# A change to a kernel

A Trainium2 kernel in Tile for eight cores. Each change is traced through the code before it is run; then its result is given, and at the end why.

## The inputs

From the reference program:

~~~python
kernel_name = 'mk_prb_d1_jaxref_r8_56cd9b'
~~~

The reference program's inputs, by name, type and shape, before any split over the cores:

~~~text
L0_attn_query: bfloat16 [16, 512, 128]
L0_attn_W_qkv: bfloat16 [384, 128]
L0_attn_b_qkv: bfloat16 [384]
L0_attn_W_out: bfloat16 [128, 128]
L0_attn_b_out: bfloat16 [128]
L0_attn_quantum_weights: bfloat16 [4, 8, 8]
L0_attn_photonic_phases: bfloat16 [16, 128]
L0_attn_entanglement_gates: bfloat16 [3, 8, 4]
L0_attn_superposition_logits: bfloat16 [4]
L0_ffn_Wg: bfloat16 [128, 8]
L0_ffn_W1: bfloat16 [8, 128, 512]
L0_ffn_b1: bfloat16 [8, 512]
L0_ffn_W2: bfloat16 [8, 512, 128]
L0_ffn_b2: bfloat16 [8, 128]
~~~

## The kernel

This version passes the check below. Parts that the changes do not touch are left out, as marked.

~~~python
import math
import concourse.bass as bass
import concourse.tile as tile
from concourse import mybir
from concourse.libnrt import PhysicalAddress, get_dma_mask_from_physical, logical_to_physical_core_id
from concourse.masks import make_identity
F32 = mybir.dt.float32
BF16 = mybir.dt.bfloat16
U16 = mybir.dt.uint16
I32 = mybir.dt.int32
AF = mybir.ActivationFunctionType
OP = mybir.AluOpType
AX = mybir.AxisListType
PI = math.pi
def input_shard_spec():
    return {"L0_attn_query": (("core_a", "core_b", "hbm"), None, None)}
def kernel(tc: tile.TileContext, ins: dict, outs: list) -> None:
    nc = tc.nc
    v, s, g, t, sy = nc.vector, nc.scalar, nc.gpsimd, nc.tensor, nc.sync
    ins = {k: h[:] for k, h in ins.items()}
    x = ins["L0_attn_query"].flatten_outer_dims()
    out = outs[0][:].flatten_outer_dims()
    with (
        tc.tile_pool(name="con", bufs=1) as con,
        tc.tile_pool(name="wk", bufs=2) as wk,
        tc.tile_pool(name="hp", bufs=2, space=bass.MemoryType.PSUM) as hp,
        tc.tile_pool(name="fp", bufs=2, space=bass.MemoryType.PSUM) as fp,
        tc.tile_pool(name="ap", bufs=4, space=bass.MemoryType.PSUM) as ap,
    ):
        def C(shape, dt, name, tag=None):
            return con.tile(shape, dt, name=name, tag=tag or name)
        idf = C([128, 128], F32, "idf")
        make_identity(nc, idf[:])
        idb = C([128, 128], BF16, "idb")
# ... lines 35 to 54 left out
        b1 = C([8, 512], BF16, "b1")
        sy.dma_start(out=b1[:], in_=ins["L0_ffn_b1"])
        b2 = C([64, 128], BF16, "b2")
        b2i = ins["L0_ffn_b2"]
        sy.dma_start(out=b2[:], in_=bass.AP(b2i.tensor, b2i.offset, [[128, 8], [0, 8], [1, 128]]))
        sl = C([128, 4], BF16, "sl")
        sy.dma_start(out=sl[:], in_=ins["L0_attn_superposition_logits"].partition_broadcast(128))
        wout = C([128, 128], BF16, "wout")
        sy.dma_start(out=wout[:], in_=ins["L0_attn_W_out"])
        bo = C([1, 128], BF16, "bo")
        sy.dma_start(out=bo[:], in_=ins["L0_attn_b_out"].unsqueeze(0))
        w1 = C([128, 8, 512], BF16, "w1")
        w1d = ins["L0_ffn_W1"].rearrange("e c h -> c e h")
        w2 = C([128, 8, 4, 128], BF16, "w2")
        w2d = ins["L0_ffn_W2"].rearrange("e (p b) c -> p e b c", b=4)
        for e in range(0, 8, 2):
            sy.dma_start(out=w1[:, e:e + 2, :], in_=w1d[:, e:e + 2, :])
# ... lines 72 to 77 left out
        v.memset(eps[:], 1e-5)
        ones = C([1, 128], BF16, "ones")
        g.memset(ones[:], 1.0)
        qbd = C([128, 2, 4, 8, 128], BF16, "qbd")
        mg = C([128, 4], F32, "mg")
        v.tensor_reduce(out=mg[:], in_=idf[:].rearrange("p (a g d) -> p g a d", a=2, g=4), axis=AX.XY, op=OP.add)
        mq = C([128, 8], F32, "mq")
        v.tensor_reduce(out=mq[:], in_=idf[:].rearrange("p (h q j) -> p q h j", h=2, q=8), axis=AX.XY, op=OP.add)
        md = C([128, 8], F32, "md")
        v.tensor_reduce(out=md[:], in_=idf[:].rearrange("p (q d) -> p q d", q=8), axis=AX.X, op=OP.add)
        def rsqrt(dst, a, n, its=2):
            yy = wk.tile([128, n], F32, name="yy", tag="yy%d" % n, bufs=1)
            v.tensor_scalar(dst.bitcast(I32), a.bitcast(I32), 1, None, OP.logical_shift_right)
            v.tensor_scalar(dst.bitcast(I32), dst.bitcast(I32), -1.0, 1597463007.0, OP.mult, OP.add)
            for _ in range(its):
                v.tensor_tensor(yy[:], dst, dst, OP.mult)
                v.scalar_tensor_tensor(yy[:], yy[:], -0.5, a, OP.mult, OP.mult)
                v.scalar_tensor_tensor(dst, yy[:], 1.5, dst, OP.add, OP.mult)
# ... lines 96 to 107 left out
        xn = C([128, 8, 128], F32, "xn")
# ... lines 109 to 113 left out
        wqkT = C([128, 256], BF16, "wqkT")
        wvT = C([128, 128], F32, "wvT")
        wps = ap.tile([128, 3, 128], BF16, name="wps", tag="a")
# ... lines 117 to 122 left out
        b1p = hp.tile([128, 4, 8], BF16, name="b1p", tag="h")
# ... lines 124 to 133 left out
        xg16 = xT16[:].rearrange("c (p g) -> c g p", g=8)
        for hh in range(2):
            xp = ap.tile([128, 4, 128], F32, name="xp", tag="a")
# ... lines 137 to 164 left out
        MG = 12582912.0
# ... lines 166 to 168 left out
        PIF = 3.1415925
        v.tensor_scalar(ang[:], ang[:], PIF, -PIF, OP.min, OP.max)
        T = C([128, 91], F32, "T")
        with tc.issue_after(xci.ins):
            sin = s.activation(T[:], ang[:], AF.Sin)
        lam = C([128, 2, 3, 7], F32, "lam")
        v.tensor_scalar(lam[:].rearrange("p a b c -> p (a b c)"), T[:, 44:86], math.sqrt(2.0), -1.0, OP.mult, OP.add)
        le0 = C([128, 2, 7], F32, "le0")
        v.tensor_tensor(le0[:], lam[:, :, 0, :], T[:, 0:14].rearrange("p (c i) -> p c i", c=2), OP.mult)
        Td = T[:, 20:44].rearrange("p (k c h) -> p k c h", k=2, c=2)
        nsd = C([128, 2, 6], F32, "nsd")
        v.tensor_scalar_mul(nsd[:], Td[:, :, 1, :], -1.0)
        kap = C([128, 4], F32, "kap")
        v.tensor_tensor(kap[:], T[:, 87:91], T[:, 87:91], OP.mult)
        v.tensor_scalar(kap[:], kap[:], -0.0225, 0.0625, OP.mult, OP.add)
        dr = C([128, 47, 128], BF16, "dr", "D9")
        dg = dr[:, 0:20]
        for h in range(6):
            for j, col in enumerate((Td[:, 0, 0, h:h + 1], Td[:, 0, 1, h:h + 1], nsd[:, 0, h:h + 1])):
                g.tensor_scalar(dg[:, j * 6 + h, :], idb[:], col, 1.0, OP.mult, OP.mult)
        for c in range(2):
            g.tensor_scalar(dg[:, 18 + c, :], idb[:], T[:, 14 + c:15 + c], 1.0, OP.mult, OP.mult)
        P2 = C([128, 2, 64], BF16, "P2")
        for c in range(2):
            v.tensor_tensor(P2[:, c], idb[:, 0:64], idb[:, 64:128], OP.add)
        cf = C([128, 27, 2], F32, "cf")
        v.tensor_copy(cf[:, 0:6, :].rearrange("p h c -> p c h"), Td[:, 1])
        v.tensor_copy(cf[:, 6:12, 0], nsd[:, 1])
        v.tensor_copy(cf[:, 6:12, 1], Td[:, 1, 0])
        v.tensor_copy(cf[:, 12:14, :], T[:, 16:20].rearrange("p (k c) -> p k c", c=2))
        for m in (0, 6):
            v.tensor_tensor(cf[:, 14 + m:20 + m, :].rearrange("p h c -> p c h"), cf[:, m:m + 6, :].rearrange("p h c -> p c h"),
                            lam[:, :, 2, 0:6], OP.mult)
        v.tensor_tensor(cf[:, 26, :], cf[:, 12, :], lam[:, :, 2, 6], OP.mult)
        rt = dr[:, 20:47]
        rt4 = rt.rearrange("p m (c x) -> p m c x", c=2)
        for eng, m0, m1 in ((v, 14, 27), (g, 0, 14)):
            eng.tensor_tensor(rt4[:, m0:m1], P2[:].unsqueeze(1).to_broadcast([128, m1 - m0, 2, 64]),
                              cf[:, m0:m1, :].unsqueeze(3).to_broadcast([128, m1 - m0, 2, 64]), OP.mult)
        swp = C([128, 128], BF16, "swp")
        v.tensor_copy(swp[:, 0:64], idb[:, 64:128])
        v.tensor_scalar_mul(swp[:, 64:128], idb[:, 0:64], -1.0)
        qk16 = C([128, 16, 8, 16], BF16, "qk16", "Q4")
        sq = C([128, 8, 256], F32, "sq", "S16")
        ss = C([128, 8, 16], F32, "ss")
        nr = C([128, 8, 16], F32, "nr")
        pjs = []
        for pr in range(4):
            pj = ap.tile([128, 2, 256], F32, name="pj", tag="a")
            pjs.append(pj)
            t.matmul(pj[:], ones[:], bq[:, 0:256].unsqueeze(1).to_broadcast([1, 2, 256]), start=True, stop=False)
            for bb in range(2):
                t.matmul(pj[:, bb, :], xg16[:, pr * 2 + bb], wqkT[:], start=False, stop=(bb == 1))
            s.activation(sq[:, pr * 2:pr * 2 + 2, :], pj[:], AF.Square)
            ssr = v.tensor_reduce(out=ss[:, pr * 2:pr * 2 + 2, :],
                            in_=sq[:, pr * 2:pr * 2 + 2, :].rearrange("p b (h d) -> p b h d", d=16), axis=AX.X, op=OP.add)
        tmp = C([128, 8, 1024], BF16, "tmp")
        gate, last = [sin], [sin]
        def experts():
            def second(n, e, hT):
                fo = fp.tile([128, 512], F32, name="fo", tag="f")
                for hb in range(4):
                    t.matmul(fo[:], w2[:, e, hb, :], hT[:, hb, :], start=(hb == 0), stop=(hb == 3))
                v.tensor_tensor(tmp[:, e, n * 512:n * 512 + 512], fo[:], cwB[:, e, n * 512:n * 512 + 512], OP.mult)
            prev = None
            for n in range(2):
                for e in range(8):
                    w1r = w1[:, e, :].rearrange("c (p b) -> c b p", b=4)
                    hT = wk.tile([128, 4, 512], BF16, name="hT", bufs=3)
                    with tc.issue_after(gate[0].ins):
                        for hb in range(4):
                            hps = hp.tile([128, 512], F32, name="hps", tag="h")
                            t.matmul(hps[:], w1r[:, hb, :], xT16[:, n * 512:n * 512 + 512], start=True, stop=True)
                            last[0] = s.activation(hT[:, hb, :], hps[:], AF.Gelu, bias=b1t[:, hb, e:e + 1])
                    if prev:
                        second(*prev)
                    prev = (n, e, hT)
                    yield
            second(*prev)
        ffn = experts()
        def pump(n=1):
            for _ in range(n):
                next(ffn, None)
        pump()
        gps = fp.tile([128, 8, 8], F32, name="gps", tag="f")
        for q in range(8):
            t.matmul(gps[:, q, :], xT32[:, q * 128:q * 128 + 128], wg[:], start=True, stop=True)
        vn = C([128, 8, 128], F32, "vn")
        sqv = C([128, 8, 128], F32, "sqv")
        ssv = C([128, 8, 8], F32, "ssv")
        nrv = C([128, 8, 8], F32, "nrv")
        for hh in range(2):
            pv = fp.tile([128, 4, 128], F32, name="pv", tag="f")
            t.matmul(pv[:], ones[:], bq[:, 256:384].unsqueeze(1).to_broadcast([1, 4, 128]), start=True, stop=False)
            for b in range(4):
                t.matmul(pv[:, b, :], xg32[:, hh * 4 + b], wvT[:], start=False, stop=(b == 3))
            s.copy(vn[:, hh * 4:hh * 4 + 4, :], pv[:])
            s.activation(sqv[:, hh * 4:hh * 4 + 4, :], pv[:], AF.Square)
        ssf = ss[:].rearrange("p a b -> p (a b)")
        v.tensor_scalar_max(ssf, ssf, 1e-24)
        rsqrt(nr[:].rearrange("p a b -> p (a b)"), ssf, 128)
        for pr in range(4):
            qkm = v.tensor_tensor(qk16[:, :, pr * 2:pr * 2 + 2, :].rearrange("p h b d -> p b h d"),
                            pjs[pr][:].rearrange("p b (h d) -> p b h d", d=16),
                            nr[:, pr * 2:pr * 2 + 2, :].unsqueeze(3).to_broadcast([128, 2, 16, 16]), OP.mult)
        with tc.issue_after(qkm.ins):
            gs = C([128, 8, 8], F32, "gs")
            v.tensor_copy(gs[:], gps[:])
            m1 = C([128, 8], F32, "m1")
            m2 = C([128, 8], F32, "m2")
            v.tensor_reduce(out=m1[:], in_=gs[:], axis=AX.X, op=OP.max)
            eq = C([128, 8, 8], F32, "eq")
            v.tensor_tensor(eq[:], gs[:], m1[:].unsqueeze(2).to_broadcast([128, 8, 8]), OP.is_equal)
            v.scalar_tensor_tensor(gs[:], eq[:], -1e30, gs[:], OP.mult, OP.add)
            v.tensor_reduce(out=m2[:], in_=gs[:], axis=AX.X, op=OP.max)
            eq2 = C([128, 8, 8], F32, "eq2")
            v.tensor_tensor(eq2[:], gs[:], m2[:].unsqueeze(2).to_broadcast([128, 8, 8]), OP.is_equal)
            v.tensor_tensor(m1[:], m1[:], m2[:], OP.subtract)
            s.activation(m1[:], m1[:], AF.Tanh, scale=0.5)
# ... lines 288 to 290 left out
            cwq = cw[:].rearrange("p e q -> p q e")
            v.tensor_tensor(eq[:], eq[:], m1[:].unsqueeze(2).to_broadcast([128, 8, 8]), OP.mult)
            v.tensor_tensor(eq2[:], eq2[:], m2[:].unsqueeze(2).to_broadcast([128, 8, 8]), OP.mult)
            cwi = v.tensor_tensor(cwq, eq[:], eq2[:], OP.add)
            cwp = fp.tile([64, 128], F32, name="cwp", tag="f")
            t.transpose(cwp[:], cw[:].rearrange("p e q -> p (e q)"), idf[:])
            cwT = C([64, 128], BF16, "cwT")
            s.copy(cwT[:], cwp[:])
            cwd = tc.dram_tile([64, 128], BF16, name="cwd")
            sy.dma_start(out=cwd[:, :], in_=cwT[:])
            cwB = C([128, 8, 1024], BF16, "cwB", "S16")
            for e in range(0, 8, 2):
                sy.dma_start(out=cwB[:, e:e + 2].rearrange("p e m -> p (e m)"),
                             in_=cwd[e * 8:e * 8 + 16, :].rearrange("a b -> (a b)").partition_broadcast(128))
        with tc.issue_after(cwi.ins):
            for hh in range(2):
                v.tensor_reduce(out=ssv[:, hh * 4:hh * 4 + 4, :],
                                in_=sqv[:, hh * 4:hh * 4 + 4, :].rearrange("p b (h d) -> p b h d", d=16), axis=AX.X, op=OP.add)
            ssvf = ssv[:].rearrange("p a b -> p (a b)")
            v.tensor_scalar_max(ssvf, ssvf, 1e-24)
            rsqrt(nrv[:].rearrange("p a b -> p (a b)"), ssvf, 64)
        X = C([128, 8, 2, 128], BF16, "X", "xn")
        X2 = C([128, 7, 256], BF16, "X2")
        for hh in range(2):
            xp2 = ap.tile([128, 4, 2, 128], BF16, name="xp2", tag="a")
            for h4 in range(4):
                h = hh * 4 + h4
                for w in range(2):
                    t.transpose(xp2[:, h4, w, :], qk16[:, w * 8 + h].rearrange("p g d -> p (g d)"), idb[:])
            v.tensor_copy(X[:, hh * 4:hh * 4 + 4], xp2[:])
            n = 4 - hh
            s.activation(X2[:, hh * 4:hh * 4 + n, :], xp2[:, 0:n].rearrange("p a b c -> p a (b c)"), AF.Square)
        pump(2)
        Y3 = C([128, 3, 2, 8, 128], BF16, "Y3")
        Xf = X[:].rearrange("p h w q -> p h (w q)")
        groups = ((0, 4), (4, 7))
        def group_tiles(name, n):
            return [wk.tile([128, n, h1 - h0, 256], BF16, name="%s%d" % (name, gi), bufs=1) for gi, (h0, h1) in enumerate(groups)]
        F = group_tiles("F", 2)
        Y = wk.tile([128, 2, 7, 256], BF16, name="Y")
        for gi, (h0, h1) in enumerate(groups):
            for c in range(2):
                for i in range(h0, h1):
                    fi = (v, g)[c].tensor_scalar(F[gi][:, c, i - h0, :], X2[:, i, :], le0[:, c, i:i + 1],
                                            T[:, c * 7 + i:c * 7 + i + 1], OP.mult, OP.add)
            for c in range(2):
                v.tensor_tensor(Y[:, c, h0:h1], F[gi][:, c], Xf[:, h0 + 1:h1 + 1, :], OP.mult)
        sg = C([128, 8, 16], F32, "sg")
        vs = C([128, 8, 8, 16], BF16, "vs")
        for k in range(2):
            S2 = group_tiles("S2", 2)
            F = group_tiles("F", 2)
            ct = group_tiles("ct", 1)
            for gi, h0, h1 in ((0, 0, 2), (0, 2, 4), (1, 4, 7)):
                o = gi * 4
                s.activation(S2[gi][:, :, h0 - o:h1 - o, :].rearrange("p c h n -> p c (h n)"),
                             Y[:, :, h0:h1, :].rearrange("p c h n -> p c (h n)"), AF.Square)
                cth = ct[gi][:, 0, h0 - o:h1 - o]
                v.tensor_tensor(cth, S2[gi][:, 0, h0 - o:h1 - o], S2[gi][:, 1, h0 - o:h1 - o], OP.add)
                if k == 1:
                    n = min(h1, 6) - h0
                    for c in range(2):
                        v.tensor_tensor(F[gi][:, c, h0 - o:h0 - o + n], cth[:, 0:n], Y[:, c, h0 + 1:h0 + n + 1, :], OP.mult)
                    if h1 == 7:
                        v.tensor_tensor(F[gi][:, 0, 2, :], cth[:, 2], Xf[:, 7, :], OP.mult)
                else:
                    for c in range(2):
                        for i in range(h0, h1):
                            fi = (v, g)[c].tensor_scalar(F[gi][:, c, i - o, :], ct[gi][:, 0, i - o, :],
                                                         lam[:, c, 1, i:i + 1], 1.0, OP.mult, OP.add)
            Yn = wk.tile([128, 2, 7, 256], BF16, name="Y") if k == 0 else None
            pump()
            if k == 0:
                for h in range(7):
                    z = ap.tile([128, 2, 256], F32, name="z", tag="a")
                    for b in range(2):
                        if h == 6:
                            t.matmul(z[:, b, :], dg[:, 18 + b, :], Xf[:, 7, :], start=True, stop=True)
                        else:
                            t.matmul(z[:, b, :], dg[:, b * 6 + h, :], Y[:, 0, h + 1, :], start=True, stop=False)
                            t.matmul(z[:, b, :], dg[:, (12, 0)[b] + h, :], Y[:, 1, h + 1, :], start=False, stop=True)
                    v.tensor_tensor(Yn[:, :, h, :], F[h // 4][:, :, h % 4, :], z[:], OP.mult)
            else:
                for h0, gh in [(h0, gh) for h0 in (0, 2, 4, 6) for gh in range(2)]:
                    lo = slice(gh * 64, gh * 64 + 64)
                    gi, o = h0 // 4, h0 % 4
                    z = ap.tile([128, 2, 2, 128], F32, name="z", tag="a")
                    for i in range(2):
                        h = h0 + i
                        if h == 7:
                            mm = [(13, Xf[lo, 7, :])]
                        elif h == 6:
                            mm = [(12, Xf[lo, 7, :]), (26, F[gi][lo, 0, 2, :])]
                        else:
                            mm = [(c * 6 + h, Y[lo, c, h + 1, :]) for c in range(2)]
                            mm += [(14 + c * 6 + h, F[gi][lo, c, o + i, :]) for c in range(2)]
                        for j, (m, rhs) in enumerate(mm):
                            zl = t.matmul(z[:, i].rearrange("p w q -> p (w q)"), rt[lo, m, :], rhs, start=(j == 0), stop=(j == len(mm) - 1))
                    (s.copy, v.tensor_copy)[gh](Y3[:, 0:2, gh, h0:h0 + 2, :].rearrange("p w h q -> p h w q"), z[:])
                    if o == 2:
                        hs = slice(h0 - 2, h0 + 2)
                        kp = ap.tile([128, 512], F32, name="kp", tag="a")
                        t.matmul(kp[:], swp[:], Y3[:, 1, gh, hs, :], start=True, stop=True)
                        s.copy(Y3[:, 2, gh, hs, :], kp[:].rearrange("p (h q) -> p h q", h=4))
                        if gh == 1:
                            for g4 in (3, 0, 1, 2):
                                if g4 == 3:
                                    g.tensor_scalar(qbd[:, :, g4, hs], Y3[:, 0, :, hs, :], mg[:, g4:g4 + 1], 1.0, OP.mult, OP.mult)
                                else:
                                    v.tensor_scalar(qbd[:, :, g4, hs], Y3[:, 0, :, hs, :], mg[:, g4:g4 + 1], None, OP.mult)
            Y = Yn
            with tc.issue_after(fi.ins):
                for hh in range(2):
                    b4 = slice(hh * 4, hh * 4 + 4)
                    if k == 0:
                        g.tensor_tensor(vn[:, b4].rearrange("p b (h d) -> p b h d", d=16),
                                        vn[:, b4].rearrange("p b (h d) -> p b h d", d=16),
                                        nrv[:, b4].unsqueeze(3).to_broadcast([128, 4, 8, 16]), OP.mult)
                        v.tensor_reduce(out=sg[:, b4], in_=vn[:, b4].rearrange("p b (h d) -> p b d h", d=16), axis=AX.X, op=OP.add)
                        v.tensor_scalar(sg[:, b4], sg[:, b4], 0.0, 2.0, OP.is_ge, OP.mult)
                        v.tensor_scalar_add(sg[:, b4], sg[:, b4], -1.0)
                    else:
                        g.tensor_tensor(vs[:, :, b4].rearrange("p h g d -> p g h d"),
                                        vn[:, b4].rearrange("p g (h d) -> p g h d", d=16),
                                        sg[:, b4].unsqueeze(2).to_broadcast([128, 4, 8, 16]), OP.mult)
            pump()
        with tc.issue_after(zl.ins):
            VL = C([128, 8, 2, 8, 8], BF16, "VL")
            vp = ap.tile([128, 8, 128], BF16, name="vp", tag="a")
            for h in range(8):
                t.transpose(vp[:, h, :], vs[:, h].rearrange("p g d -> p (g d)"), idb[:])
            vpr = vp[:].rearrange("p j (q x hf) -> p hf x q j", q=8, hf=2)
            for hf in range(2):
                s.copy(VL[:, :, hf], vpr[:, hf])
        wor = C([128, 8, 128], BF16, "wor")
        wor8 = C([128, 8, 8, 16], BF16, "wor8")
        v.tensor_copy(wor8[:], wout[:].rearrange("o (i d) -> o i d", d=16).unsqueeze(2).to_broadcast([128, 8, 8, 16]))
        for hh in range(2):
            wops = ap.tile([128, 4, 128], F32, name="wops", tag="a")
            for i4 in range(4):
                i = hh * 4 + i4
                t.matmul(wops[:, i4, :], wor8[:, i].rearrange("o q d -> o (q d)"), idb[:], start=True, stop=True)
            v.tensor_scalar(wor[:, hh * 4:hh * 4 + 4], wops[:], T[:, 86:87], None, OP.mult)
        slm = C([128, 1], F32, "slm")
        v.tensor_reduce(out=slm[:], in_=sl[:], axis=AX.X, op=OP.max)
        sup = C([128, 4], F32, "sup")
        v.tensor_scalar(sup[:], sl[:], slm[:], None, OP.subtract)
# ... lines 438 to 441 left out
        def soft(sb, after):
            sqs = sqss[sb]
            A = wk.tile([128, 32, 8], F32, name="A", bufs=2)
            sqv = sqs[:].rearrange("p g a b c -> p (g a) b c")
            v.tensor_tensor(A[:], sqv[:, :, 0, :], sqv[:, :, 1, :], OP.add)
            mx = wk.tile([128, 32], F32, name="mx", bufs=2)
            v.tensor_reduce(out=mx[:], in_=A[:], axis=AX.X, op=OP.max)
            v.tensor_tensor(A[:], A[:], mx[:].unsqueeze(2).to_broadcast([128, 32, 8]), OP.subtract)
            E_ = wk.tile([128, 4, 32, 8], F32, name="E_", tag="Y")
            Z = wk.tile([128, 128], F32, name="Z", bufs=2)
            with tc.issue_after(after.ins):
                for c in range(4):
                    ei = s.activation(E_[:, c], A[:], AF.Exp, scale=kap[:, c:c + 1])
            Ev = E_[:].rearrange("p c n j -> p (c n) j")
            v.tensor_reduce(out=Z[:], in_=Ev, axis=AX.X, op=OP.add)
            v.reciprocal(Z[:], Z[:])
            evi = v.tensor_tensor(Ev, Ev, Z[:].unsqueeze(2).to_broadcast([128, 128, 8]), OP.mult)
            if sb == 0:
                with tc.issue_after(ei.ins):
                    ei = s.activation(sup[:], sup[:], AF.Exp)
                    with tc.issue_after(evi.ins):
                        v.tensor_reduce(out=sm[:], in_=sup[:], axis=AX.X, op=OP.add)
                        v.reciprocal(sm[:], sm[:])
                        v.tensor_scalar(sup[:], sup[:], sm[:], None, OP.mult)
                        v.tensor_scalar_mul(e6[:], sup[:], 1e-6)
            return Ev, ei
        def root(Ev, after):
            w16 = wk.tile([128, 4, 2, 128], BF16, name="w16", bufs=2)
            with tc.issue_after(after.ins):
                r = s.activation(w16[:].rearrange("p a b c -> p (a b c)"), Ev.rearrange("p a b -> p (a b)"), AF.Sqrt, bias=e12[:])
            w16s.append(w16)
            return r
        sqss, w16s = [], []
        for sb in range(2):
            sqs = C([128, 2, 16, 2, 8], F32, "sqs%d" % sb, ("X2", "sqv")[sb])
            sqss.append(sqs)
            sps = [ap.tile([128, 16, 16], F32, name="sp%d" % gh, tag="a") for gh in range(2)]
            for col in range(16):
                if sb == 0 and col % 8 == 4:
                    pump()
                if sb == 1 and col == 4:
                    pump()
                hf, q = col // 8, col % 8
                for gh in range(2):
                    for tt in range(4):
                        p = q * 16 + sb * 8 + tt * 2 + hf
                        sl_ = t.matmul(sps[gh][tt * 32:tt * 32 + 32, col, :], qbd[:, gh, :, :, p].rearrange("p a b -> p (a b)"),
                                       Y3[:, 1:3, gh, :, p], start=True, stop=True)
            for gh in range(2):
                sqa = s.activation(sqs[:, gh].rearrange("p a b c -> p (a b c)"), sps[gh][:].rearrange("p a b -> p (a b)"), AF.Square)
            if sb == 0:
                Ev0, gate[0] = soft(0, sqa)
            else:
                r0 = root(Ev0, last[0])
                Ev1, ei = soft(1, r0)
                gate[0] = root(Ev1, ei)
            if sb == 0:
                with tc.issue_after(sl_.ins):
                    VT = C([128, 8, 128], BF16, "VT", "Q4")
                    vp2 = ap.tile([128, 8, 128], BF16, name="vp2", tag="a")
                    for k in range(8):
                        t.transpose(vp2[:, k, :], VL[:, k].rearrange("p a b c -> p (a b c)"), idb[:])
                    v.tensor_copy(VT[:], vp2[:])
                    Vb = C([128, 64, 8, 16], BF16, "Vb")
                    for q in range(8):
                        g.tensor_scalar(Vb[:, :, q, :], VT[:].rearrange("p a (b d) -> p (a b) d", d=16), mq[:, q:q + 1], 1.0,
                                        OP.mult, OP.mult)
        wob = C([128, 8, 8, 128], BF16, "wob", "qbd")
        for q in range(8):
            g.tensor_scalar(wob[:, :, q, :], wor[:], md[:, q:q + 1], 1.0, OP.mult, OP.mult)
        b2x = C([64, 8, 128], BF16, "b2x")
        for q in range(8):
            g.tensor_scalar(b2x[:, q], b2[:], mk[:, q:q + 1], 1.0, OP.mult, OP.mult)
        am = C([128, 4, 2, 512], BF16, "am", "D9")
        for sb in range(2):
            w16 = w16s[sb]
            wT = C([128, 4, 2, 128], BF16, "wT%d" % sb, ("xn", "vn")[sb])
            wp = ap.tile([128, 4, 2, 128], BF16, name="wp", tag="a")
            for c in range(4):
                for gh in range(2):
                    t.transpose(wp[:, c, gh, :], w16[:, c, gh, :], idb[:])
                v.tensor_scalar(wT[:, c], wp[:, c], sup[:, c:c + 1], None, OP.mult)
            Wb = wk.tile([128, 4, 4, 2, 64], BF16, name="Wb", tag=("F0", "S20")[sb], bufs=1)
            for th in range(2):
                wvs = [ap.tile([128, 4, 2, 8, 8], F32, name="wv%d" % hf, tag="a") for hf in range(2)]
                for t2 in range(2):
                    for gg in range(8):
                        for hf in range(2):
                            lo = hf * 64
                            tt = th * 2 + t2
                            o = tt * 32 + (gg % 4) * 8
                            t.matmul(wvs[hf][:, :, t2, gg, :],
                                     Vb[lo:lo + 64, (sb * 4 + tt) * 8 + gg].rearrange("p a b -> p (a b)"),
                                     wT[lo:lo + 64, :, gg // 4, o:o + 8], start=True, stop=True)
# ... lines 536 to 552 left out
        with tc.collective(replica_groups=[list(range(8))], shared_outs=[e_[:] for e_ in ev], sems=2) as cc:
            yps = [ap.tile([128, 4, 128], F32, name="yp", tag="a") for n in range(2)]
            def add(n, es):
                for e in es:
                    for q4 in range(4):
                        m = (n * 4 + q4) * 128
                        t.matmul(yps[n][:, q4, :], tmp[:, e, m:m + 128], idb[:], start=False, stop=False)
# ... lines 560 to 586 left out
~~~

## The check

Each version is built for the chip and then run in the instruction-level simulator with its race detector on. The run must end, and the outputs must be finite and agree with the reference within bounds. A version can fail by a data race, a semaphore race, a deadlock, NaN or inf, wrong values, a read of memory that it has not written, or a refusal by the build. The simulator fills memory that was never written with NaN and refuses most reads of bytes that still belong to an earlier tile. Tile gives a tile its slot at its first write; tiles of one tag take their slots in the order in which the code first writes them, while other ready work may be reordered; a deadlock over slots is found when the kernel is built.

## Change 1, to the kernel above

~~~diff
--- before.py
+++ after.py
@@ -78,7 +78,6 @@
         v.memset(eps[:], 1e-5)
         ones = C([1, 128], BF16, "ones")
         g.memset(ones[:], 1.0)
-        qbd = C([128, 2, 4, 8, 128], BF16, "qbd")
         mg = C([128, 4], F32, "mg")
         v.tensor_reduce(out=mg[:], in_=idf[:].rearrange("p (a g d) -> p g a d", a=2, g=4), axis=AX.XY, op=OP.add)
         mq = C([128, 8], F32, "mq")
@@ -181,13 +180,19 @@
         kap = C([128, 4], F32, "kap")
         v.tensor_tensor(kap[:], T[:, 87:91], T[:, 87:91], OP.mult)
         v.tensor_scalar(kap[:], kap[:], -0.0225, 0.0625, OP.mult, OP.add)
-        dr = C([128, 47, 128], BF16, "dr", "D9")
-        dg = dr[:, 0:20]
+        lc = C([128, 4, 6], F32, "lc")
+        for j, (c, co) in enumerate(((0, Td[:, 0, 0]), (1, Td[:, 0, 1]), (0, nsd[:, 0]), (1, Td[:, 0, 0]))):
+            v.tensor_tensor(lc[:, j], co, lam[:, c, 1, 0:6], OP.mult)
+        l7 = C([128, 2], F32, "l7")
+        v.tensor_tensor(l7[:], lam[:, :, 1, 6], T[:, 14:16], OP.mult)
+        dg = C([128, 46, 128], BF16, "dg", "qbd")
         for h in range(6):
-            for j, col in enumerate((Td[:, 0, 0, h:h + 1], Td[:, 0, 1, h:h + 1], nsd[:, 0, h:h + 1])):
+            cols = [Td[:, 0, 0, h:h + 1], Td[:, 0, 1, h:h + 1], nsd[:, 0, h:h + 1]] + [lc[:, j, h:h + 1] for j in range(4)]
+            for j, col in enumerate(cols):
                 g.tensor_scalar(dg[:, j * 6 + h, :], idb[:], col, 1.0, OP.mult, OP.mult)
         for c in range(2):
-            g.tensor_scalar(dg[:, 18 + c, :], idb[:], T[:, 14 + c:15 + c], 1.0, OP.mult, OP.mult)
+            g.tensor_scalar(dg[:, 42 + c, :], idb[:], T[:, 14 + c:15 + c], 1.0, OP.mult, OP.mult)
+            g.tensor_scalar(dg[:, 44 + c, :], idb[:], l7[:, c:c + 1], 1.0, OP.mult, OP.mult)
         P2 = C([128, 2, 64], BF16, "P2")
         for c in range(2):
             v.tensor_tensor(P2[:, c], idb[:, 0:64], idb[:, 64:128], OP.add)
@@ -200,8 +205,8 @@
             v.tensor_tensor(cf[:, 14 + m:20 + m, :].rearrange("p h c -> p c h"), cf[:, m:m + 6, :].rearrange("p h c -> p c h"),
                             lam[:, :, 2, 0:6], OP.mult)
         v.tensor_tensor(cf[:, 26, :], cf[:, 12, :], lam[:, :, 2, 6], OP.mult)
-        rt = dr[:, 20:47]
-        rt4 = rt.rearrange("p m (c x) -> p m c x", c=2)
+        rt = C([128, 27, 128], BF16, "rt", "D9")
+        rt4 = rt[:].rearrange("p m (c x) -> p m c x", c=2)
         for eng, m0, m1 in ((v, 14, 27), (g, 0, 14)):
             eng.tensor_tensor(rt4[:, m0:m1], P2[:].unsqueeze(1).to_broadcast([128, m1 - m0, 2, 64]),
                               cf[:, m0:m1, :].unsqueeze(3).to_broadcast([128, m1 - m0, 2, 64]), OP.mult)
@@ -218,12 +223,12 @@
             pjs.append(pj)
             t.matmul(pj[:], ones[:], bq[:, 0:256].unsqueeze(1).to_broadcast([1, 2, 256]), start=True, stop=False)
             for bb in range(2):
-                t.matmul(pj[:, bb, :], xg16[:, pr * 2 + bb], wqkT[:], start=False, stop=(bb == 1))
+                ssm = t.matmul(pj[:, bb, :], xg16[:, pr * 2 + bb], wqkT[:], start=False, stop=(bb == 1))
             s.activation(sq[:, pr * 2:pr * 2 + 2, :], pj[:], AF.Square)
             ssr = v.tensor_reduce(out=ss[:, pr * 2:pr * 2 + 2, :],
                             in_=sq[:, pr * 2:pr * 2 + 2, :].rearrange("p b (h d) -> p b h d", d=16), axis=AX.X, op=OP.add)
         tmp = C([128, 8, 1024], BF16, "tmp")
-        gate, last = [sin], [sin]
+        gate, last, pe_gate = [sin], [sin], [ssm]
         def experts():
             def second(n, e, hT):
                 fo = fp.tile([128, 512], F32, name="fo", tag="f")
@@ -235,7 +240,7 @@
                 for e in range(8):
                     w1r = w1[:, e, :].rearrange("c (p b) -> c b p", b=4)
                     hT = wk.tile([128, 4, 512], BF16, name="hT", bufs=3)
-                    with tc.issue_after(gate[0].ins):
+                    with tc.issue_after(gate[0].ins), tc.issue_after(pe_gate[0].ins):
                         for hb in range(4):
                             hps = hp.tile([128, 512], F32, name="hps", tag="h")
                             t.matmul(hps[:], w1r[:, hb, :], xT16[:, n * 512:n * 512 + 512], start=True, stop=True)
@@ -257,13 +262,14 @@
         sqv = C([128, 8, 128], F32, "sqv")
         ssv = C([128, 8, 8], F32, "ssv")
         nrv = C([128, 8, 8], F32, "nrv")
-        for hh in range(2):
+        def project_v(hh):
             pv = fp.tile([128, 4, 128], F32, name="pv", tag="f")
             t.matmul(pv[:], ones[:], bq[:, 256:384].unsqueeze(1).to_broadcast([1, 4, 128]), start=True, stop=False)
             for b in range(4):
                 t.matmul(pv[:, b, :], xg32[:, hh * 4 + b], wvT[:], start=False, stop=(b == 3))
             s.copy(vn[:, hh * 4:hh * 4 + 4, :], pv[:])
             s.activation(sqv[:, hh * 4:hh * 4 + 4, :], pv[:], AF.Square)
+        project_v(0)
         ssf = ss[:].rearrange("p a b -> p (a b)")
         v.tensor_scalar_max(ssf, ssf, 1e-24)
         rsqrt(nr[:].rearrange("p a b -> p (a b)"), ssf, 128)
@@ -271,7 +277,19 @@
             qkm = v.tensor_tensor(qk16[:, :, pr * 2:pr * 2 + 2, :].rearrange("p h b d -> p b h d"),
                             pjs[pr][:].rearrange("p b (h d) -> p b h d", d=16),
                             nr[:, pr * 2:pr * 2 + 2, :].unsqueeze(3).to_broadcast([128, 2, 16, 16]), OP.mult)
-        with tc.issue_after(qkm.ins):
+        X = C([128, 8, 2, 128], BF16, "X", "xn")
+        X2 = C([128, 7, 256], BF16, "X2")
+        for hh in range(2):
+            xp2 = ap.tile([128, 4, 2, 128], BF16, name="xp2", tag="a")
+            for h4 in range(4):
+                h = hh * 4 + h4
+                for w in range(2):
+                    xpi = t.transpose(xp2[:, h4, w, :], qk16[:, w * 8 + h].rearrange("p g d -> p (g d)"), idb[:])
+            xi = v.tensor_copy(X[:, hh * 4:hh * 4 + 4], xp2[:])
+            n = 4 - hh
+            x2i = s.activation(X2[:, hh * 4:hh * 4 + n, :], xp2[:, 0:n].rearrange("p a b c -> p a (b c)"), AF.Square)
+        gate[0], pe_gate[0] = x2i, xpi
+        with tc.issue_after(xi.ins):
             gs = C([128, 8, 8], F32, "gs")
             v.tensor_copy(gs[:], gps[:])
             m1 = C([128, 8], F32, "m1")
@@ -302,24 +320,8 @@
             for e in range(0, 8, 2):
                 sy.dma_start(out=cwB[:, e:e + 2].rearrange("p e m -> p (e m)"),
                              in_=cwd[e * 8:e * 8 + 16, :].rearrange("a b -> (a b)").partition_broadcast(128))
-        with tc.issue_after(cwi.ins):
-            for hh in range(2):
-                v.tensor_reduce(out=ssv[:, hh * 4:hh * 4 + 4, :],
-                                in_=sqv[:, hh * 4:hh * 4 + 4, :].rearrange("p b (h d) -> p b h d", d=16), axis=AX.X, op=OP.add)
-            ssvf = ssv[:].rearrange("p a b -> p (a b)")
-            v.tensor_scalar_max(ssvf, ssvf, 1e-24)
-            rsqrt(nrv[:].rearrange("p a b -> p (a b)"), ssvf, 64)
-        X = C([128, 8, 2, 128], BF16, "X", "xn")
-        X2 = C([128, 7, 256], BF16, "X2")
-        for hh in range(2):
-            xp2 = ap.tile([128, 4, 2, 128], BF16, name="xp2", tag="a")
-            for h4 in range(4):
-                h = hh * 4 + h4
-                for w in range(2):
-                    t.transpose(xp2[:, h4, w, :], qk16[:, w * 8 + h].rearrange("p g d -> p (g d)"), idb[:])
-            v.tensor_copy(X[:, hh * 4:hh * 4 + 4], xp2[:])
-            n = 4 - hh
-            s.activation(X2[:, hh * 4:hh * 4 + n, :], xp2[:, 0:n].rearrange("p a b c -> p a (b c)"), AF.Square)
+        with tc.issue_after(xpi.ins), tc.issue_after(x2i.ins):
+            project_v(1)
         pump(2)
         Y3 = C([128, 3, 2, 8, 128], BF16, "Y3")
         Xf = X[:].rearrange("p h w q -> p h (w q)")
@@ -334,7 +336,14 @@
                     fi = (v, g)[c].tensor_scalar(F[gi][:, c, i - h0, :], X2[:, i, :], le0[:, c, i:i + 1],
                                             T[:, c * 7 + i:c * 7 + i + 1], OP.mult, OP.add)
             for c in range(2):
-                v.tensor_tensor(Y[:, c, h0:h1], F[gi][:, c], Xf[:, h0 + 1:h1 + 1, :], OP.mult)
+                y0i = v.tensor_tensor(Y[:, c, h0:h1], F[gi][:, c], Xf[:, h0 + 1:h1 + 1, :], OP.mult)
+        with tc.issue_after(y0i.ins):
+            for hh in range(2):
+                v.tensor_reduce(out=ssv[:, hh * 4:hh * 4 + 4, :],
+                                in_=sqv[:, hh * 4:hh * 4 + 4, :].rearrange("p b (h d) -> p b h d", d=16), axis=AX.X, op=OP.add)
+            ssvf = ssv[:].rearrange("p a b -> p (a b)")
+            v.tensor_scalar_max(ssvf, ssvf, 1e-24)
+            rsqrt(nrv[:].rearrange("p a b -> p (a b)"), ssvf, 64)
         sg = C([128, 8, 16], F32, "sg")
         vs = C([128, 8, 8, 16], BF16, "vs")
         for k in range(2):
@@ -347,30 +356,46 @@
                              Y[:, :, h0:h1, :].rearrange("p c h n -> p c (h n)"), AF.Square)
                 cth = ct[gi][:, 0, h0 - o:h1 - o]
                 v.tensor_tensor(cth, S2[gi][:, 0, h0 - o:h1 - o], S2[gi][:, 1, h0 - o:h1 - o], OP.add)
-                if k == 1:
-                    n = min(h1, 6) - h0
-                    for c in range(2):
-                        v.tensor_tensor(F[gi][:, c, h0 - o:h0 - o + n], cth[:, 0:n], Y[:, c, h0 + 1:h0 + n + 1, :], OP.mult)
-                    if h1 == 7:
-                        v.tensor_tensor(F[gi][:, 0, 2, :], cth[:, 2], Xf[:, 7, :], OP.mult)
-                else:
-                    for c in range(2):
-                        for i in range(h0, h1):
-                            fi = (v, g)[c].tensor_scalar(F[gi][:, c, i - o, :], ct[gi][:, 0, i - o, :],
-                                                         lam[:, c, 1, i:i + 1], 1.0, OP.mult, OP.add)
+                n = min(h1, 6) - h0
+                for c in range(2):
+                    v.tensor_tensor(F[gi][:, c, h0 - o:h0 - o + n], cth[:, 0:n], Y[:, c, h0 + 1:h0 + n + 1, :], OP.mult)
+                if h1 == 7:
+                    v.tensor_tensor(F[gi][:, 0, 2, :], cth[:, 2], Xf[:, 7, :], OP.mult)
             Yn = wk.tile([128, 2, 7, 256], BF16, name="Y") if k == 0 else None
             pump()
             if k == 0:
                 for h in range(7):
                     z = ap.tile([128, 2, 256], F32, name="z", tag="a")
-                    for b in range(2):
+                    for c in range(2):
                         if h == 6:
-                            t.matmul(z[:, b, :], dg[:, 18 + b, :], Xf[:, 7, :], start=True, stop=True)
+                            mm = [(42 + c, Xf[:, 7, :]), (44 + c, F[1][:, 0, 2, :])]
                         else:
-                            t.matmul(z[:, b, :], dg[:, b * 6 + h, :], Y[:, 0, h + 1, :], start=True, stop=False)
-                            t.matmul(z[:, b, :], dg[:, (12, 0)[b] + h, :], Y[:, 1, h + 1, :], start=False, stop=True)
-                    v.tensor_tensor(Yn[:, :, h, :], F[h // 4][:, :, h % 4, :], z[:], OP.mult)
+                            Fh = F[h // 4][:, :, h % 4, :]
+                            mm = [(c * 6 + h, Y[:, 0, h + 1, :]), ((12, 0)[c] + h, Y[:, 1, h + 1, :]),
+                                  (18 + c * 6 + h, Fh[:, 0]), (30 + c * 6 + h, Fh[:, 1])]
+                        for j, (m, rhs) in enumerate(mm):
+                            t.matmul(z[:, c, :], dg[:, m, :], rhs, start=(j == 0), stop=(j == len(mm) - 1))
+                    (v.tensor_copy, s.copy)[h % 2](Yn[:, :, h, :], z[:])
+                qbd = C([128, 2, 4, 8, 128], BF16, "qbd")
             else:
+                def transpose_v():
+                    VL = C([128, 8, 2, 8, 8], BF16, "VL")
+                    vp = ap.tile([128, 8, 128], BF16, name="vp", tag="a")
+                    for h in range(8):
+                        t.transpose(vp[:, h, :], vs[:, h].rearrange("p g d -> p (g d)"), idb[:])
+                    vpr = vp[:].rearrange("p j (q x hf) -> p hf x q j", q=8, hf=2)
+                    for hf in range(2):
+                        s.copy(VL[:, :, hf], vpr[:, hf])
+                    VT = C([128, 8, 128], BF16, "VT", "Q4")
+                    vp2 = ap.tile([128, 8, 128], BF16, name="vp2", tag="a")
+                    for k in range(8):
+                        t.transpose(vp2[:, k, :], VL[:, k].rearrange("p a b c -> p (a b c)"), idb[:])
+                    v.tensor_copy(VT[:], vp2[:])
+                    Vb = C([128, 64, 8, 16], BF16, "Vb")
+                    for q in range(8):
+                        g.tensor_scalar(Vb[:, :, q, :], VT[:].rearrange("p a (b d) -> p (a b) d", d=16), mq[:, q:q + 1], 1.0,
+                                        OP.mult, OP.mult)
+                    return Vb
                 for h0, gh in [(h0, gh) for h0 in (0, 2, 4, 6) for gh in range(2)]:
                     lo = slice(gh * 64, gh * 64 + 64)
                     gi, o = h0 // 4, h0 % 4
@@ -387,6 +412,8 @@
                         for j, (m, rhs) in enumerate(mm):
                             zl = t.matmul(z[:, i].rearrange("p w q -> p (w q)"), rt[lo, m, :], rhs, start=(j == 0), stop=(j == len(mm) - 1))
                     (s.copy, v.tensor_copy)[gh](Y3[:, 0:2, gh, h0:h0 + 2, :].rearrange("p w h q -> p h w q"), z[:])
+                    if h0 == 4 and gh == 1:
+                        Vb = transpose_v()
                     if o == 2:
                         hs = slice(h0 - 2, h0 + 2)
                         kp = ap.tile([128, 512], F32, name="kp", tag="a")
@@ -394,7 +421,7 @@
                         s.copy(Y3[:, 2, gh, hs, :], kp[:].rearrange("p (h q) -> p h q", h=4))
                         if gh == 1:
                             for g4 in (3, 0, 1, 2):
-                                if g4 == 3:
+                                if g4 == 3 and h0 == 2:
                                     g.tensor_scalar(qbd[:, :, g4, hs], Y3[:, 0, :, hs, :], mg[:, g4:g4 + 1], 1.0, OP.mult, OP.mult)
                                 else:
                                     v.tensor_scalar(qbd[:, :, g4, hs], Y3[:, 0, :, hs, :], mg[:, g4:g4 + 1], None, OP.mult)
@@ -414,14 +441,6 @@
                                         vn[:, b4].rearrange("p g (h d) -> p g h d", d=16),
                                         sg[:, b4].unsqueeze(2).to_broadcast([128, 4, 8, 16]), OP.mult)
             pump()
-        with tc.issue_after(zl.ins):
-            VL = C([128, 8, 2, 8, 8], BF16, "VL")
-            vp = ap.tile([128, 8, 128], BF16, name="vp", tag="a")
-            for h in range(8):
-                t.transpose(vp[:, h, :], vs[:, h].rearrange("p g d -> p (g d)"), idb[:])
-            vpr = vp[:].rearrange("p j (q x hf) -> p hf x q j", q=8, hf=2)
-            for hf in range(2):
-                s.copy(VL[:, :, hf], vpr[:, hf])
         wor = C([128, 8, 128], BF16, "wor")
         wor8 = C([128, 8, 8, 16], BF16, "wor8")
         v.tensor_copy(wor8[:], wout[:].rearrange("o (i d) -> o i d", d=16).unsqueeze(2).to_broadcast([128, 8, 8, 16]))
@@ -477,9 +496,7 @@
             sqss.append(sqs)
             sps = [ap.tile([128, 16, 16], F32, name="sp%d" % gh, tag="a") for gh in range(2)]
             for col in range(16):
-                if sb == 0 and col % 8 == 4:
-                    pump()
-                if sb == 1 and col == 4:
+                if col == 0:
                     pump()
                 hf, q = col // 8, col % 8
                 for gh in range(2):
@@ -489,23 +506,10 @@
                                        Y3[:, 1:3, gh, :, p], start=True, stop=True)
             for gh in range(2):
                 sqa = s.activation(sqs[:, gh].rearrange("p a b c -> p (a b c)"), sps[gh][:].rearrange("p a b -> p (a b)"), AF.Square)
-            if sb == 0:
-                Ev0, gate[0] = soft(0, sqa)
-            else:
-                r0 = root(Ev0, last[0])
-                Ev1, ei = soft(1, r0)
-                gate[0] = root(Ev1, ei)
-            if sb == 0:
-                with tc.issue_after(sl_.ins):
-                    VT = C([128, 8, 128], BF16, "VT", "Q4")
-                    vp2 = ap.tile([128, 8, 128], BF16, name="vp2", tag="a")
-                    for k in range(8):
-                        t.transpose(vp2[:, k, :], VL[:, k].rearrange("p a b c -> p (a b c)"), idb[:])
-                    v.tensor_copy(VT[:], vp2[:])
-                    Vb = C([128, 64, 8, 16], BF16, "Vb")
-                    for q in range(8):
-                        g.tensor_scalar(Vb[:, :, q, :], VT[:].rearrange("p a (b d) -> p (a b) d", d=16), mq[:, q:q + 1], 1.0,
-                                        OP.mult, OP.mult)
+        Ev0, ei = soft(0, sqa)
+        Ev1, ei = soft(1, ei)
+        r0 = root(Ev0, ei)
+        gate[0] = root(Ev1, r0)
         wob = C([128, 8, 8, 128], BF16, "wob", "qbd")
         for q in range(8):
             g.tensor_scalar(wob[:, :, q, :], wor[:], md[:, q:q + 1], 1.0, OP.mult, OP.mult)
~~~

### Trace

1. Hunks in order.
 - `qbd` allocation removed from the start.
 - New `lc` [128,4,6], `l7` [128,2]. `dg` becomes 46 blocks under tag "qbd", replacing the first 20 blocks of `dr`.
 - `rt` becomes its own 27-block tile under tag "D9".
 - `ssm` is recorded, `pe_gate` is added, and the expert gate now covers two engines.
 - `project_v(hh)` becomes a function; half 0 is called in the old place, half 1 after the `cwB` DMAs.
 - `X`/`X2` transposes move ahead of the gating arithmetic.
 - The `ssv`/`nrv` work moves behind `y0i`.
 - The k = 0 factor now goes through matmuls with `dg` blocks 18 to 41, 44 and 45; `Yn` is a copy of `z`; `qbd` is created there.
 - `transpose_v` is defined in the k = 1 branch and called at `h0 == 4 and gh == 1`. It holds VL, VT and Vb; the old VL and VT/Vb blocks are removed.
 - One `qbd` build moves from GpSimd to VectorE for the second half.
 - `pump` at col 0; softmax and root are reordered after the sb loop.

2. Tag "qbd". `dg` is 46*128*2 = 11776 bytes, `qbd` is 2*4*8*128*2 = 16384 and `wob` is 8*8*128*2 = 16384. The slot stays 16384. The order of first writes is dg, qbd, wob. The last `dg` read is in the k = 0 `z` loop at h = 6, and the first `qbd` write is in k = 1 at h0 = 2. No `dg` read follows, so the handover is acyclic. Tag "D9" holds rt at 6912 bytes, then am at 8192, below the former 12032.

3. Are the new `dg` indices consistent? `cols` has 7 entries, so j*6 + h runs 0 to 41. Blocks 18+h, 24+h, 30+h, 36+h hold lc 0 to 3: lam0*Td00, lam1*Td01, lam0*nsd, lam1*Td00. For c = 0, h = 0 the matmuls use 0, 12, 18, 30: Td00·Y0 + nsd·Y1 + lam0·Td00·F0 + lam0·nsd·F1, with F = ct·Y. That expands (1 + lam0·ct)·z0. For c = 1 they use 6, 0, 24, 36, which match Td01, Td00 and their lam1 multiples. For h = 6 they use 42+c with Xf and 44+c with `F[1][:, 0, 2, :]`, written by the `if h1 == 7` line. Algebra and shapes agree.

4. Are the F bytes written for every h in k = 0? The pieces (0,0,2), (0,2,4), (1,4,7) give n = 2, 2, 2, so F[0] columns 0 to 3 and F[1] columns 0 and 1 are written for both c, and F[1] column 2 for c = 0. h = 5 reads F[1] column 1. All are covered.

5. PSUM slots around the moved `X` block. `pjs` holds all four "a" slots. `xp2` needs one, and pj 0 is released after its `qkm` multiply, which needs only `ss`. The transposes need all four multiplies, and none of those needs xp2, so no cycle forms. On "f" the order is gps, pv0, cwp, pv1, fo. `gs` copies gps after `xi`, pv0 is freed by its copy and square, and cwp is freed by `s.copy(cwT[:], cwp[:])`. pv1 waits on xpi and x2i, both earlier in the code. The first `pump()` issues no `fo`, since prev is None. That chain closes.

6. Who writes `vn`, `sqv`, `ssv`, `nrv` before use? project_v(0) and project_v(1) both stand before the `y0i` reductions, and `nrv` is first read in the k = 0 tail. `fi` is now set only in the initial F loop, and it is still bound when `tc.issue_after(fi.ins)` runs for either k.

7. Now `transpose_v`. It reads `t.transpose(vp[:, h, :], vs[:, h].rearrange("p g d -> p (g d)"), idb[:])` for h = 0 to 7. Who writes `vs` first? The only write in the printed code is `g.tensor_tensor(vs[:, :, b4]...` in the `else` of `if k == 0:` inside `with tc.issue_after(fi.ins):`. That block stands after `Y = Yn`, at the tail of the loop body.
 - Trip k = 0: the `z` branch takes the `if k == 0` arm, so transpose_v is not even defined. The tail multiplies `vn` and builds `sg`; `vs` is untouched.
 - Trip k = 1: the `else` arm defines transpose_v and runs (0,0), (0,1), (2,0), (2,1), (4,0), (4,1). At (4,1) it calls `Vb = transpose_v()`. Only after (6,1) does the tail run and write `vs`.

8. Might a hidden move have put the `vs` write earlier? The hunk headers go from -394 +421 to -414 +441, an offset of 27 on both, and the last hunk's context still ends with the `vs` multiply and `pump()`. The block did not move. In the old code the VL block followed the whole k loop, so both halves of `vs` were written first. That ordering is gone with the removed block.

9. Can the scheduler repair it? Dependencies follow the order in which the code states accesses: the eight transposes come first, and the later GpSimd writes become write-after-read behind them. No write of `vs` precedes the transposes, so no read-after-write edge exists. `vs` has its slot only from its first write, which comes after the read. The read therefore meets a tile that nothing has filled, certain on every schedule. Had it gone through, wrong values would flow via VL, VT and Vb into the output.

10. Remaining places. VT in "Q4" follows qk16, whose readers, the transposes into xp2, stand earlier. In the score loop, two sp tiles per sb fill the four "a" slots, and `sqa` frees each pair. `E_` under tag "Y" has two buffers: E0 and E1 follow Y and Yn, whose last reads are in the k = 1 `z` matmuls. w16 has two buffers for two roots. `qbd` on VectorE reads SBUF with a per-partition scalar, legal as its neighbours are. The lines after the collective are left out.

11. Weighing. The `vs` read before its only write is met on every schedule. Because the tile has no slot at that point, the build may report it in another form, such as a wait for a slot that never comes, but the root is a read of unwritten memory. Wrong values in the output would come only after that. No other fault was found. The forecast is a refusal for reading memory that was never written.

Verdict before the run: it reads memory that it has not written, or goes out of bounds (chance of passing: 4 in 100).

### Result

The version produced NaN or inf.

~~~text
concourse.bass_interp.WorkerFailure: Worker process crashed during simulation: 1 (exit code 1), 2 (exit code 1), 3 (exit code 1), 4 (exit code 1), 5 (exit code 1), 6 (exit code 1), 7 (exit code 1), 8 (exit code 1)
Worker 1 raised bass_rust.NonfiniteError: vp_802 has 65536 nan elements, 100%
(The other workers' errors are in this exception's `raised`, and on stderr.)
~~~

## Trying a fix

Steps 7 to 9 found this fault. `vp_802` is the `vp` that `transpose_v` fills from the unwritten `vs`; its 65536 elements fit 128 x 8 x 128 bf16 counted as four-byte words. `vs` needs only `vn` and `sg`, ready in the k = 0 tail, so its write belongs there.

~~~diff
--- before.py
+++ after.py
@@ -437,5 +437,4 @@
                         v.tensor_scalar(sg[:, b4], sg[:, b4], 0.0, 2.0, OP.is_ge, OP.mult)
                         v.tensor_scalar_add(sg[:, b4], sg[:, b4], -1.0)
-                    else:
                         g.tensor_tensor(vs[:, :, b4].rearrange("p h g d -> p g h d"),
                                         vn[:, b4].rearrange("p g (h d) -> p g h d", d=16),
~~~

Both halves of `vs` are now written once, in the tail of k = 0, after the `vn` and `sg` they read and before `transpose_v` is called in k = 1. No tile or byte is added, and no cycle over slots appears. What remains is what the NaN hid: the score loop now pumps twice where it pumped three times, and left-out lines must drain the experts. That is a small risk. Chance of passing: 86 in 100.

The patched version passed the check.

The pass confirms that filling `vs` in the k = 0 tail removes the NaN; it was not run on a chip. The patch cures the fault and gives up nothing of the change; in the k = 1 trip the `hh` loop of that tail now issues nothing, and only the `pump()` after it still runs. "counted as four-byte words" is not settled: one `vpr[:, hf]` half of `vp`, 128 x 8 x 8 x 8, also gives 65536. "left-out lines must drain the experts" was a guess at unprinted code.

## Why change 1 failed

A dependency follows program order: a read with no earlier write in the code has nothing to wait for, and no schedule supplies one. Before the change the VL block stood after the k loop, behind both `vs` writes, and that position alone protected it.

On a chip (not run) the harm is real: the transposes would read whatever those SBUF bytes held, so the values carried into `VT` and `Vb` would be wrong.

The trace in hindsight. Step 7 decided it, and the cause was right.

Step 11 misjudged how the fault would surface. Its "a refusal for reading memory that was never written" is false: the run let the read of `vs` pass and stopped on NaN in `vp`. Its doubt that the build might object to the missing slot is settled, since the program was built and simulated.

Step 10's "whose last reads are in the k = 1 `z` matmuls" is false for the first Y: after `Y = Yn` only the second is read in k = 1, and the first is last read in the k = 0 ones.

Step 8's "the last hunk's context still ends with the `vs` multiply and `pump()`" is misworded: the hunk at -414 +441 opens with the end of that multiply and `pump()`, and it is not the diff's last hunk. Its conclusion that the block did not move is right.

The pass of the patched version bears out steps 7 and 8: writing `vs` one trip earlier was enough.

To carry over. When a block is moved earlier in the code, find for each tile it reads a write that still stands before it in program order. Where the block moves into a trip of a loop, a write in the tail of that same trip comes too late.
